# A change to a kernel

A Trainium2 kernel in Tile. Each change is traced through the code before it is run; then its result is given, and at the end why.

## The inputs

From the reference program:

~~~python
kernel_name = 'mk_adj_preln_d4_adj_128_f2ca2a'
~~~

The reference program's inputs, by name, type and shape:

~~~text
x: float32 [64, 256, 128]
adj: float32 [64, 256, 256]
L0_gnn_W: float32 [128, 128]
L0_gnn_b: float32 [128]
L1_gnn_att_w: float32 [256]
L1_gnn_att_b: float32 []
L2_gnn_W1: float32 [256, 128]
L2_gnn_b1: float32 [128]
L2_gnn_g1: float32 [128]
L2_gnn_be1: float32 [128]
L2_gnn_W2: float32 [256, 128]
L2_gnn_b2: float32 [128]
L2_gnn_g2: float32 [128]
L2_gnn_be2: float32 [128]
L3_gnn_ws0: float32 [128, 128]
L3_gnn_bs0: float32 [128]
L3_gnn_wd0: float32 [128, 128]
L3_gnn_bd0: float32 [128]
L3_gnn_wn0: float32 [128, 128]
L3_gnn_bn0: float32 [128]
L3_gnn_wu0: float32 [384, 128]
L3_gnn_bu0: float32 [128]
L3_gnn_ws1: float32 [128, 128]
L3_gnn_bs1: float32 [128]
L3_gnn_wd1: float32 [128, 128]
L3_gnn_bd1: float32 [128]
L3_gnn_wn1: float32 [128, 128]
L3_gnn_bn1: float32 [128]
L3_gnn_wu1: float32 [384, 128]
L3_gnn_bu1: float32 [128]
L3_gnn_ws2: float32 [256, 128]
L3_gnn_bs2: float32 [128]
L3_gnn_wd2: float32 [256, 128]
L3_gnn_bd2: float32 [128]
L3_gnn_wn2: float32 [256, 128]
L3_gnn_bn2: float32 [128]
L3_gnn_wu2: float32 [384, 128]
L3_gnn_bu2: float32 [128]
L3_gnn_ws3: float32 [384, 128]
L3_gnn_bs3: float32 [128]
L3_gnn_wd3: float32 [384, 128]
L3_gnn_bd3: float32 [128]
L3_gnn_wn3: float32 [384, 128]
L3_gnn_bn3: float32 [128]
L3_gnn_wu3: float32 [384, 128]
L3_gnn_bu3: float32 [128]
~~~

## The kernel

This version passes the check below. Parts that the changes do not touch are left out, as marked.

~~~python
from contextlib import ExitStack
import concourse.bass as bass
import concourse.tile as tile
from concourse import mybir
from concourse._compat import with_exitstack
from concourse.masks import make_identity
F32 = mybir.dt.float32
AF = mybir.ActivationFunctionType
ALU = mybir.AluOpType
AX = mybir.AxisListType
BF16 = mybir.dt.bfloat16
FP16 = mybir.dt.float16
P = 128
N = 256
NC = N // P
D = 128
GI = 8
GS = 4
IB, NIB = 32, 8
JB, NJB = 86, 3
NQ = P // IB
ROWS = P - IB
NT = NIB * NJB
NF = NC * NJB
CAP = 128
TB = 4
TE = 6
GAPL, GAPM, GAPE, SETL = 0.4, 0.2, 0.15, 1.0
MSGS = 4
LN_EPS = 1e-5
DEG_EPS = 1e-6
MIN_NORM = 1e-15
U_MAX = 1.0 - 2.0**-23
L2_EPS = 1e-12
SIG_MIN, SIG_MAX = -87.0, 43.0
TINY = 1e-12
def in_turn(main, side):
    got, live = [None, None], [main, side]
    while any(live):
        for n in (0, 0, 1):
            if live[n] is not None:
                try:
                    next(live[n])
                except StopIteration as e:
                    got[n], live[n] = e.value, None
    return got
class Graph:
    pass
class Clock:
    WINDOW, FED = 3.4133, 0.36
    AFTER = {"vector": 0.034, "scalar": 0.034, "gpsimd": 0.07, "tensor": 0.055, "sync": 0.06}
    SETS = {AF.Exp: "natural_log_exp_and_others", AF.Ln: "natural_log_exp_and_others"}
    SETS |= {AF.Gelu: "gelu_and_others", AF.Tanh: "gelu_and_others"}
    def __init__(self, tc):
        self.tc, self.nc = tc, tc.nc
        self.free, self.written, self.read = {}, {}, {}
        self.now = self.end = 0.0
        self.set = self.first = self.kind = self.issue = None
        self.data, self.shares, self.held = 0.0, False, [0.0, 0.0]
        self.window, self.fed, self.full = self.WINDOW, 0.0, True
    def __getattr__(self, name):
        return Engine(self, name, getattr(self.nc, name))
    def since(self, time):
        self.end = self.now = max(self.end, time)
    def cost(self, engine, name, begin, out, args, kw):
        def columns(x):
            n = 1
            for k in x.shape[1:]:
                n *= k
            return n
        n = columns(out)
        if engine == "vector":
            if name in ("tensor_reduce", "bn_stats"):
                n = columns(kw.get("in_", args[1] if len(args) > 1 else None))
            each = {"reciprocal": 0.0055, "tensor_tensor_scan": 0.002}.get(name, 0.00105)
            ends = 0.15 + 0.06 * sum(hasattr(x, "ap") and x.free_size() == 1 for x in args[2:])
            if name == "tensor_tensor" and args[1].dtype == FP16 or self.shares and name.startswith("tensor_scalar"):
                each /= 2
            elif name == "tensor_tensor_reduce":
                ends += 0.04
            ends += n * each
            return ends - 0.082, ends
        if engine == "scalar":
            func = kw.get("func", args[2] if len(args) > 2 else None)
            ends = 0.16 + n * 0.00085 + (0.04 if func else 0)
            ends += sum(0.09 for k in ("bias", "scale") if hasattr(kw.get(k), "shape"))
            if func in self.SETS and self.set != self.SETS[func]:
                self.set = self.SETS[func]
                self.tc.keep_in_program_order(self.nc.scalar.preload_act_table_set(self.set))
                ends += 1.28
            return ends - 0.1 + (0.19 if "accum_out" in kw else 0), ends + (0.2 if "accum_out" in kw else 0)
        if engine == "gpsimd":
            if len(args) > 3 and args[3] == ALU.pow:
                ends = 0.37 + 0.158 * n
            else:
                base, each = {"tensor_tensor": (0.2, 0.0021), "tensor_scalar": (0.23, 0.0031)}.get(name, (0.16, 0.0009))
                ends = base + n * each
            return ends - 0.025, ends
        if engine == "tensor":
            lhsT, rhs = ([kw.get(k, args[p]) if len(args) > p else kw[k] for p, k in ((1, "lhsT"), (2, "rhs"))])
            if name == "transpose":
                lhsT, rhs = rhs, lhsT
            rows, wide = lhsT.shape[0], columns(lhsT)
            n, kind = columns(rhs), (rows <= IB, wide <= IB)
            if name == "transpose":
                busy, ends, fed = 0.12, 0.27, 2
            elif lhsT.dtype == BF16:
                busy, ends, fed = max(0.025, n / 2400 / (4 if rows <= IB else 1)), 0.2, 1
            elif wide <= IB:
                busy, ends, fed = max(0.03, n / 600 / 4), 0.25, 4
            else:
                busy, ends, fed = max(0.22, n / 590), 0.25 + n / 800, 4
            if self.kind != kind and True in (self.kind or ()):
                busy += 0.15
            self.kind = kind
            while begin > self.window:
                self.full = self.fed > self.FED * self.WINDOW * 2400
                self.fed, self.window = 0.0, self.window + self.WINDOW
            self.fed += fed * n * rows * wide / P**2
            return (busy, ends) if self.full else (2 * busy, 1.6 * ends)
        moved = out.shape[0] * n * 1.6e-5
        return max(0.4, moved), 1.7 + moved
    def could(self, time, engine, functions, shares):
        other = functions and functions != self.set
        if shares:
            time = max(time, self.held[engine == "vector"])
        return max(time, self.free.get(engine, 0.0)) + (SETL if other else 0.0)
    fill = None
    def keep_warm(self, begin):
        lhsT, rhs, out = self.fill
        gap = begin - self.free.get("tensor", 0.0)
        n = int((gap - GAPM) / GAPE) if gap > GAPL and begin > 100 else 0
        if any(end > self.free.get("tensor", 0.0) for end, _ in self.read.get(out.name, {}).values()):
            n = 0
        for _ in range(n):
            self.tc.keep_in_program_order(
                self.nc.tensor.matmul(out, lhsT=lhsT, rhs=rhs, start=False, stop=False, skip_group_check=True)
            )
            self.fed += rhs.shape[1]
    @staticmethod
    def box(x):
        (step, n), *free = x.ap
        p, f = divmod(x.offset, step) if step else (0, x.offset)
        return x.name, (p, p + n, f, f + 1 + sum(abs(k) * (m - 1) for k, m in free))
    @staticmethod
    def shared(engine, name, ins):
        wide = [x for x in ins if x.ap[1:] and (len(x.ap) > 2 or x.ap[1][1] > 1)]
        if engine == "gpsimd":
            return bool(wide) and name in ("tensor_tensor", "tensor_copy") and max(x.free_size() for x in wide) >= P
        if engine != "vector" or any(x.name.startswith(("bank", "pagg")) for x in ins):
            return False
        if name.startswith("tensor_scalar") or name == "tensor_copy":
            return True
        two = ("tensor_tensor", "scalar_tensor_tensor", "tensor_tensor_reduce")
        return name in two and len({x.dtype for x in ins}) == 1
    @staticmethod
    def meet(a, b):
        return a[0] < b[1] and b[0] < a[1] and a[2] < b[3] and b[2] < a[3]
    def took(self, engine, name, args, kw):
        tiles = [(k, x) for k, x in (*enumerate(args), *kw.items()) if hasattr(x, "shape") and hasattr(x, "name")]
        out = kw.get("out", args[0] if args else None)
        ins = [self.box(x) for k, x in tiles if k not in (0, "out", "accum_out")]
        outs = [self.box(x) for k, x in tiles if k in (0, "out", "accum_out")]
        begin = self.now
        after = self.AFTER[engine]
        for at, of in ((self.written, ins), (self.written, outs), (self.read, outs)):
            for name_, box in of:
                for other, (end, by) in at.get(name_, {}).items():
                    if (by != engine or of is ins and engine != "tensor") and self.meet(box, other):
                        begin = max(begin, end + after)
        self.data = max(self.data, begin)
        begin = max(begin, self.free.get(engine, 0.0))
        self.shares = self.shared(engine, name, [x for k, x in tiles if k not in (0, "out", "accum_out")])
        if self.shares:
            begin = max(begin, self.held[engine == "vector"])
        self.issue = begin
        if engine == "tensor" and self.fill:
            self.keep_warm(begin)
        busy, ends = self.cost(engine, name, begin, out, args, kw)
        self.free[engine] = begin + busy
        if self.shares:
            self.held[engine == "gpsimd"] = begin + ends
        for at, of in ((self.read, ins), (self.written, outs)):
            for name_, box in of:
                at.setdefault(name_, {})[box] = begin + ends, engine
        return begin + ends
class Engine:
    def __init__(self, clock, name, engine):
        self.clock, self.name, self.engine = clock, name, engine
    def __getattr__(self, op):
        f = getattr(self.engine, op)
        def issue(*args, **kw):
            c = self.clock
            func = kw.get("func", args[2] if self.name == "scalar" and len(args) > 2 else None)
            fresh, c.fresh = not c.first, (self.name, c.SETS.get(func))
            c.end = max(c.end, c.took(self.name, op, args, kw))
            if fresh:
                c.first = *c.fresh, c.shares
            return c.tc.keep_in_program_order(f(*args, **kw))
        return issue
class Sparse:
    def __init__(self, ctx, tc, w, most):
        self.tc, self.nc, self.w, self.most = tc, tc.nc, w, most
        self.const = ctx.enter_context(tc.tile_pool(name="const", bufs=1))
        self.nc = self.clock = Clock(tc)
        self.sb = ctx.enter_context(tc.tile_pool(name="sb", bufs=2))
        psum = bass.MemoryType.PSUM
        self.free = {"ps": 7, "psa": 1}
        for name, bufs in self.free.items():
            setattr(self, name, ctx.enter_context(tc.tile_pool(name=name, bufs=bufs, space=psum)))
        self.free |= {"msg": MSGS, "pre": 3}
        self.closed = {name: [0.0] * n for name, n in self.free.items()}
    def t(self, name, shape, bufs=None, dtype=F32):
        return self.sb.tile(shape, dtype, tag=name, name=name, bufs=bufs)
    def bank(self, pool, shape=(P, NC, N)):
        yield from self.take(pool.name)
        return pool.tile(list(shape), F32, tag="bank", name="bank")
    def take(self, name):
        while not self.closed[name]:
            yield
        time = self.closed[name].pop(0)
        if time > self.clock.end:
            self.clock.since(time)
            yield
    def close(self, pool):
        self.give(pool.name)
    def give(self, name):
        self.closed[name].append(self.clock.end)
    def c(self, name, shape, dtype=F32):
        return self.const.tile(shape, dtype, tag=name, name=name)
    def column(self, name, src, out=None):
        if out is None:
            out = self.c(name, [P, 1])
        self.nc.sync.dma_start(out=out, in_=src.rearrange("(p o) -> p o", o=1))
        return out
    def row(self, name, src, out=None):
        if out is None:
            out = self.c(name, [P, src.shape[0]])
        self.nc.sync.dma_start(out=out, in_=src.rearrange("(o f) -> o f", o=1).broadcast_to([P, src.shape[0]]))
        return out
    def matrix(self, name, src, pool=None):
        k = src.shape[0] // P
        out = (pool or self.const).tile([P, k, src.shape[1]], F32, tag=name, name=name)
        self.nc.sync.dma_start(out=out, in_=src.rearrange("(k p) n -> p k n", p=P))
        return out
    def full(self, name, shape, value):
        out = self.c(name, shape)
        self.nc.vector.memset(out, value)
        return out
    def mm(self, out, pairs):
        for n, (lhsT, rhs) in enumerate(pairs):
            self.nc.tensor.matmul(out, lhsT=lhsT, rhs=rhs, start=n == 0, stop=n == len(pairs) - 1)
    def pow(self, out, base, exponent):
        self.nc.gpsimd.tensor_tensor(out, base, exponent, ALU.pow)
    def rsqrt(self, out, base, least, op=ALU.add):
        self.nc.gpsimd.tensor_scalar(out, base, least, None, op)
        self.pow(out, out, self.mhalf[:, : out.shape[1]])
    def dot(self, out, a, b):
        junk = self.t("junk", [P, D], bufs=1)
        self.nc.vector.tensor_tensor_reduce(
            out=junk, in0=a, in1=b, scale=1.0, scalar=0.0, op0=ALU.mult, op1=ALU.add, accum_out=out
        )
    @staticmethod
    def over(row, n):
        return row.rearrange("p (o d) -> p o d", o=1).to_broadcast([P, n, row.shape[1]])
    @staticmethod
    def along(col, n):
        return col.rearrange("p (k o) -> p k o", o=1).to_broadcast([P, col.shape[1], n])
    @staticmethod
    def width(j):
        return min(JB, N - j * JB)
    def ready(self, n, part):
        return self.left[part] >= n and all(self.left[other] > n - k for other, k in self.behind[part])
    def at(self, n, part):
        times = [self.when.get((other, n - k), 0.0) for other, k in [(part, 1)] + self.behind[part]]
        return max(times)
    def leave(self, n, part):
        self.left[part] = n + 1
        self.when[part, n] = self.clock.end
    def together(self, n, pieces):
        ends = []
        def piece(one):
            yield from one
            ends.append(self.clock.end)
        self.live += [[self.clock.end, n, "", piece(one), None, self.clock.end] for one in pieces]
        while len(ends) < len(pieces):
            yield
        self.clock.since(max(ends))
    def enter(self, n, old, new):
        while not self.ready(n, new):
            yield
        self.leave(n, old)
        self.clock.since(self.at(n, new))
        yield
    def setup(self):
        nc, w = self.nc, self.w
        self.ident = self.c("ident", [P, P])
        make_identity(self.tc.nc, self.ident)
        self.ones = self.full("ones", [P, P], 1.0)
        self.half = self.full("half", [P, 2 * NC], 0.5)
        self.mhalf = self.full("mhalf", [P, NT], -0.5)
        self.setup_lanes()
        self.w0 = self.matrix("w0", w["L0_gnn_W"])
        self.b0 = self.row("b0", w["L0_gnn_b"])
        self.attw = self.c("attw", [P, 2])
        self.column(None, w["L1_gnn_att_w"][D : 2 * D], self.attw[:, 0:1])
        self.column(None, w["L1_gnn_att_w"][0:D], self.attw[:, 1:2])
        self.attb = self.row("attb", w["L1_gnn_att_b"])
        self.w1 = self.matrix("w1", w["L2_gnn_W1"])
        wsum = self.c("wsum", [P, 2])
        nc.vector.tensor_reduce(wsum, self.w1, AX.X, ALU.add)
        nc.vector.tensor_scalar_mul(wsum, wsum, 1.0 / D)
        for k in range(2):
            nc.vector.tensor_scalar(self.w1[:, k, :], self.w1[:, k, :], wsum[:, k : k + 1], None, ALU.subtract)
        self.b1 = self.row("b1", w["L2_gnn_b1"])
        bsum = self.c("bsum", [P, 1])
        nc.vector.tensor_reduce(bsum, self.b1, AX.X, ALU.add)
        nc.vector.tensor_scalar_mul(bsum, bsum, -1.0 / D)
        nc.vector.tensor_scalar(self.b1, self.b1, bsum[:, 0:1], None, ALU.add)
        self.g1 = self.row("g1", w["L2_gnn_g1"])
        nc.vector.tensor_scalar_mul(self.g1, self.g1, float(D) ** 0.5)
        self.be1 = self.row("be1", w["L2_gnn_be1"])
        self.products()
        self.w2 = self.matrix("w2", w["L2_gnn_W2"])
        self.b2 = self.row("b2", w["L2_gnn_b2"])
        self.g2 = self.row("g2", w["L2_gnn_g2"])
        self.be2 = self.row("be2", w["L2_gnn_be2"])
        self.pagg = self.psa.tile([P, 2, NC, D], F32, tag="pagg", name="pagg")
        nc.vector.memset(self.pagg, 0.0)
        self.clock.fill = self.identb, self.off[:, 0], self.pagg[:, 1].rearrange("p c d -> p (c d)")
    def products(self):
        nc = self.nc
        w1, b1, g1 = self.w1, self.b1, self.g1
        turned = self.table[:, 2, 6:, :]
        pt = self.ps.tile([P, 2, D], F32, tag="bank", name="bank")
        for k in range(2):
            nc.tensor.transpose(pt[:, k, :], w1[:, k, :], self.ident)
        nc.vector.tensor_copy(turned, pt)
        col = self.c("b1col", [P, 1])
        pb = self.ps.tile([P, 4], F32, tag="bank", name="bank")
# ... lines 341 to 351 left out
        pq = self.ps.tile([P, D], F32, tag="bank", name="bank")
# ... lines 353 to 360 left out
        nc.vector.tensor_tensor(self.w1g, w1, self.over(g1, 2), ALU.mult)
    def fold(self):
        nc, w = self.nc, self.w
        self.wsd, self.bsd, self.wn, self.bu = [], [], [], []
        room = self.table.rearrange("p j i d -> p (j i d)")
        turn = 0
        def matrix(at, src):
            k = src.shape[0] // P
            out = room[:, at : at + src.shape[0]].rearrange("p (k n) -> p k n", k=k)
            nc.sync.dma_start(out=out, in_=src.rearrange("(k p) n -> p k n", p=P))
            return out
# ... lines 372 to 549 left out
        for a, of in enumerate((adj, g.adjT)):
# ... lines 551 to 570 left out
        for k, of in enumerate((g.adjT, g.adj)):
            nc.gpsimd.tensor_tensor(of, of, self.over(binv[:, k, :], NC), ALU.mult)
            yield
    def lanes(self, n, g):
# ... lines 575 to 589 left out
        at = self.t("at", [P, 2, NF])
# ... lines 591 to 610 left out
        held = self.t("held", [P, NF, CAP], bufs=1, dtype=FP16)
# ... lines 612 to 626 left out
        def block_row(i):
            c, q = divmod(i, NQ)
            rows = slice(q * IB, (q + 1) * IB)
            pr = yield from self.bank(self.ps, (P, NJB, CAP))
            for j in range(NJB):
                f = c * NJB + j
                self.mm(pr[:, j, :], [(pos[rows, f, :], own[rows, f, :])])
            yield
            nc.vector.tensor_tensor(g.hot[:, i * NJB : (i + 1) * NJB, :], pr, self.lane1, ALU.is_equal)
            yield
            self.close(self.ps)
            yield
        def targets(q):
            rows = slice(q * IB, (q + 1) * IB)
            pr = yield from self.bank(self.ps, (P, NC, NJB, IB))
            for c in range(NC):
                for j in range(NJB):
                    f = c * NJB + j
                    self.mm(pr[:, c, j, :], [(own[rows, f, :], pos[rows, f, P - IB :])])
            yield
            nc.scalar.copy(g.tgt.rearrange("p (c q j) t -> p c q j t", c=NC, q=NQ)[:, :, q, :, :IB], pr)
            yield
            self.close(self.ps)
            yield
        yield from self.together(n, [block_row(i) for i in range(NIB)] + [targets(q) for q in range(NQ)])
# ... lines 652 to 718 left out
    def layer1(self, n, g):
# ... lines 720 to 750 left out
        rows = self.t("rows", [P, 2, N])
# ... lines 752 to 761 left out
        def gate():
            for c in range(NC):
                nc.vector.tensor_scalar(z[:, c, :], ni, neg[:, c, 0:1], SIG_MAX, ALU.add, ALU.min)
                yield
            nc.scalar.activation(z, z, AF.Exp)
            yield
            nc.scalar.activation(z, z, AF.Ln, bias=1.0)
            yield
# ... lines 770 to 904 left out
        yield
    def messages(self, pre, m, rs):
        nc = self.nc
        nc.vector.tensor_tensor(m, pre, self.along(rs, D), ALU.mult)
        yield
        self.close(self.ps)
        self.give("pre")
        yield
        nc.scalar.activation(m, m, AF.Gelu)
        yield
    def squares(self, out, of):
        junk = self.t("junka", [P, N], bufs=1)[:, :D]
        self.nc.scalar.activation(junk[: of.shape[0]], of, AF.Square, accum_out=out)
    def layer2(self, n, g):
# ... lines 919 to 927 left out
        def turned():
            pt = yield from self.bank(self.ps, (P, N))
            self.mm(pt, [(self.q, hT)])
            yield
            nc.scalar.activation(t2, pt, AF.Identity, bias=self.qb)
            yield
            self.close(self.ps)
            yield
        def near_squares():
            pa = yield from self.bank(self.ps, (P, NJB, D))
            for j in range(NJB):
                w = self.width(j)
                self.mm(pa[:w, j, :], [(hT[:, j * JB : j * JB + w], self.w1[:, 0, :])])
            yield
            for j in range(NJB):
                w = self.width(j)
                self.squares(a2[:w, j : j + 1], pa[:w, j, :])
                yield
            self.close(self.ps)
            yield
        def far_squares():
            pc = yield from self.bank(self.ps, (P, NC, D + 1))
            for c in range(NC):
                self.mm(pc[:, c, :], [(hT[:, c * P : (c + 1) * P], self.w1c)])
            yield
            for c in range(NC):
                self.squares(c2[:, c : c + 1], pc[:, c, :D])
                yield
            nc.vector.scalar_tensor_tensor(c2, pc[:, :, D], self.b1sq, c2, ALU.add, ALU.add)
            yield
            self.close(self.ps)
            yield
        def diagonal():
            po = yield from self.bank(self.ps, (P, NC, D))
            for c in range(NC):
                self.mm(po[:, c, :], [(hT[:, c * P : (c + 1) * P], self.w1own)])
            yield
            nc.vector.tensor_tensor(own, po, self.over(self.b1, NC), ALU.add)
            yield
            self.close(self.ps)
            yield
            for c in range(NC):
                self.squares(var[:, NT + c : NT + c + 1], own[:, c, :])
                yield
        def sources():
            pa = yield from self.bank(self.ps, (P, NJB, D))
            for j in range(NJB):
                w = self.width(j)
                self.mm(pa[:w, j, :], [(hT[:, j * JB : j * JB + w], self.w1g[:, 0, :])])
            yield
            a = self.near
            w = self.width(NJB - 1)
            b1 = self.over(self.b1g, NJB)
            nc.vector.tensor_tensor(a[:JB, : NJB - 1], pa[:JB, : NJB - 1], b1[:JB, : NJB - 1], ALU.add)
            yield
            nc.vector.tensor_tensor(a[:w, NJB - 1], pa[:w, NJB - 1], self.b1g[:w], ALU.add)
            yield
            self.close(self.ps)
            for j in range(NJB):
                while self.gathered[j] < NC * n or not self.folded:
                    yield
                near = a[:, j].rearrange("p (o d) -> p o d", o=1).to_broadcast([ROWS, NIB, D])
                nc.sync.dma_start(out=table[:ROWS, j], in_=near)
                yield
        def targets():
            pc = yield from self.bank(self.ps, (P, NC, D))
            for c in range(NC):
                self.mm(pc[:, c, :], [(hT[:, c * P : (c + 1) * P], self.w1g[:, 1, :])])
            yield
            far = self.t("far", [P, NC * D], bufs=1)
            nc.scalar.copy(far, pc.rearrange("p c d -> p (c d)"))
            yield
            self.close(self.ps)
            while min(self.gathered) < NC * n or not self.folded:
                yield
            for q in range(NQ):
                of = self.over(far, NJB)[q * IB : (q + 1) * IB]
                rows = table[ROWS:, :, q * NC : (q + 1) * NC].rearrange("p j c d -> p j (c d)")
                nc.sync.dma_start(out=rows, in_=of)
                yield
        yield from self.together(n, [turned(), near_squares(), far_squares()])
        yield from self.enter(n, "layer2", "pairs")
        def adjacent(js):
            pt = yield from self.bank(self.ps)
            for k, j in enumerate(js):
                w = self.width(j)
                for c in range(NC):
                    nc.tensor.transpose(pt[:w, k, c * P : (c + 1) * P], g.adj[:, c, j * JB : j * JB + w], self.ident)
            yield
            for k, j in enumerate(js):
# ... lines 1018 to 1039 left out
        def far():
            for q in range(NQ):
                of = c2[q * IB : (q + 1) * IB].rearrange("p (o c) -> p o c", o=1).to_broadcast([IB, NJB, NC])
                nc.scalar.copy(entries[P - IB :, :, q::NQ, 2 * IB], of)
                yield
        yield from self.together(n, [f(js) for f in (adjacent, sums) for js in ((0, 1), (2,))] + [far()])
        g.wgt = self.t("wgt", [P, NT, IB], bufs=2)
        def entries_of(t0):
            pq = yield from self.bank(self.ps, (P, TE, 2 * IB + 1))
            for t in range(t0, t0 + TE):
                i, j = divmod(t, NJB)
                self.mm(pq[:, t - t0, :], [(g.hot[:, t, :], entries[:, j, i, :])])
            yield
            tgt = g.tgt[:, t0 : t0 + TE, :]
            nc.vector.tensor_tensor(g.wgt[:, t0 : t0 + TE, :], pq[:, :, :IB], tgt[:, :, :IB], ALU.mult)
            yield
            own2 = self.t("own2", [P, TE, IB + 1])
            nc.vector.tensor_tensor(own2, pq[:, :, IB:], tgt, ALU.mult)
            yield
            self.close(self.ps)
            nc.vector.tensor_reduce(var[:, t0 : t0 + TE], own2, AX.X, ALU.add)
            yield
        yield from self.together(n, [entries_of(t0) for t0 in range(0, NT, TE)] + [sources(), targets(), diagonal()])
        rs = self.t("rs2", [P, NT + NC])
        nc.vector.tensor_scalar(rs, var, 0.0, D * LN_EPS, ALU.max, ALU.add)
        yield
        nc.scalar.activation(rs, rs, AF.Ln)
        yield
        std = self.t("std", [P, NT])
        nc.scalar.activation(std, rs[:, :NT], AF.Exp, scale=0.5)
        yield
        nc.scalar.activation(rs, rs, AF.Exp, scale=-0.5)
        yield
        pt = yield from self.bank(self.ps, (P, P))
        nc.tensor.transpose(pt[:NT], std, self.ident)
        yield
        stdT = self.t("stdT", [NT, P])
        nc.scalar.copy(stdT, pt[:NT])
        yield
        self.close(self.ps)
        nc.sync.dma_start(out=g.hot[JB : JB + 1], in_=stdT)
        yield
        yield from self.enter(n, "pairs", "messages")
        g.sums = 0
        pagg = self.pagg[:, 0]
        def own_messages():
            for c in range(NC):
                nc.vector.scalar_tensor_tensor(
                    own[:, c, :], own[:, c, :], rs[:, NT + c : NT + c + 1], self.g1, ALU.mult, ALU.mult
                )
                yield
            nc.vector.tensor_tensor(own, own, self.over(self.be1, NC), ALU.add)
            yield
            nc.scalar.activation(own, own, AF.Gelu)
            yield
        def block_sums(c, j):
            ts = [(c * NQ + q) * NJB + j for q in range(NQ)]
            yield from self.take("pre")
            pre = yield from self.bank(self.ps, (P, TB, CAP))
            for q, t in enumerate(ts):
                self.mm(pre[:, q, :], [(g.hot[:, t, :], table[:, j, q * NC + c, :])])
            self.gathered[j] += 1
            yield
            yield from self.take("msg")
            m = self.t("msg", [P, TB, D], bufs=MSGS)
            yield from self.messages(pre, m, rs[:, ts[0] : ts[-1] + 1 : NJB])
            g.sums += 1
            for q, t in enumerate(ts):
                nc.tensor.matmul(
                    pagg[q * IB : (q + 1) * IB, c, :],
                    lhsT=g.wgt[:, t, :],
                    rhs=m[:, q, :],
                    start=g.sums == 1,
                    stop=g.sums == NC * NJB,
                    skip_group_check=True,
                )
            self.give("msg")
            yield
        yield from self.together(n, [block_sums(c, j) for j in range(NJB) for c in range(NC)] + [own_messages()])
        while not self.ready(n, "update"):
            yield
        agg = self.t("agg", [P, NC, D], bufs=1)
# ... lines 1122 to 1128 left out
        for c in range(NC):
            nc.tensor.transpose(pt[:, c * P : (c + 1) * P], agg[:, c, :], self.ident)
        yield
        aggT = self.t("aggT", [P, N], bufs=1)
# ... lines 1133 to 1154 left out
    def layer3(self, n, g):
# ... lines 1156 to 1159 left out
        for k in range(4):
            if k == 2:
                yield from self.enter(n, "layer3", "end")
            ins = {0: [0], 1: [1], 2: [2, 1], 3: [3, 1, 0]}[k]
            psd = yield from self.bank(self.ps)
# ... lines 1165 to 1173 left out
            if k < 3:
# ... lines 1175 to 1179 left out
                yield
                f.append(self.t(f"f{k + 1}", [P, N], bufs=2 if k < 2 else 1))
                nc.scalar.activation(f[-1], po, AF.Tanh, bias=self.bu[k])
                yield
                self.close(self.ps)
                yield
            else:
                po = yield from self.bank(self.ps, (P, NC, D))
                for c in range(NC):
# ... lines 1189 to 1202 left out
        yield
        nc.sync.dma_start(out=g.out.rearrange("(c p) d -> p c d", p=P), in_=xo)
        yield
    def load(self, n, g, x, adj, out):
        nc = self.nc
        g.x, g.adj, g.out = self.t("x", [P, NC, D]), self.t("adj", [P, NC, N], bufs=7), out[n]
        nc.sync.dma_start(out=g.adj, in_=adj[n].rearrange("(c p) n -> p c n", p=P))
        nc.sync.dma_start(out=g.x, in_=x[n].rearrange("(c p) d -> p c d", p=P))
        yield
    def run(self, x, adj, out, B):
        def point(one):
            at = []
            while hasattr(one, "gi_frame") and one.gi_frame:
                at.append((one.gi_code.co_name, one.gi_frame.f_lineno))
                one = one.gi_yieldfrom
            return tuple(at)
        first = {}
        layers = {
            "load": (lambda n, g: self.load(n, g, x, adj, out), "load"),
            "adjacency": (self.adjacency, "adjacency"),
            "scaled": (self.scaled, "scaled"),
            "layer0": (self.layer0, "layer0"),
            "lanes": (self.lanes, "hot"),
            "layer1": (self.layer1, "map"),
            "layer2": (self.layer2, "update"),
            "layer3": (self.layer3, "end"),
        }
        self.behind = {
            "load": [("end", 7), ("layer0", 2)],
            "adjacency": [("load", 0), ("layer0", 2), ("end", 6)],
            "scaled": [("pairs", 0)],
            "layer0": [("adjacency", 0), ("map", 3)],
            "lanes": [("load", 0), ("places", 2)],
            "places": [("hot", 2)],
            "hot": [("messages", 3), ("pairs", 3)],
# ... lines 1238 to 1242 left out
            "messages": [],
            "update": [("end", 2)],
            "layer3": [("update", 0), ("scaled", 0)],
            "end": [],
        }
        graphs = [Graph() for _ in range(B)]
        clock = self.clock
        loaded = self.load(0, graphs[0], x, adj, out)
        next(loaded)
        self.setup()
        self.left = dict.fromkeys(self.behind, 0)
        self.when = {}
        begun = dict.fromkeys(layers, 0)
        lead = {}
        live = self.live = [[clock.end, -1, "", self.fold(), None, clock.end]]
        live.append([clock.end, 0, "load", loaded, "load", clock.end])
        begun["load"] = 1
        while self.left["end"] < B:
            for name, (layer, last) in layers.items():
                n = begun[name]
                if n < B and self.ready(n, name):
                    live.append([self.at(n, name), n, name, layer(n, graphs[n]), last, self.at(n, name)])
                    begun[name] += 1
            points = [point(one[3]) for one in live]
            begin = [clock.could(one[0] + lead.get(p, 0.0), *first.get(p, (None, None, False))) for one, p in zip(live, points)]
            soon = min(begin) + 0.05
            k = min((k for k in range(len(live)) if begin[k] <= soon), key=lambda k: (live[k][1], begin[k]))
            one = live[k]
            clock.now, clock.end = min(one[0], one[5]), one[0]
            clock.data = 0.0
            clock.first = clock.issue = None
            over = next(one[3], live) is live
            if clock.first:
                first[points[k]] = clock.first
                lead[points[k]] = clock.data - one[0]
                one[5] = clock.issue
            else:
                one[5] = clock.end
            one[0] = max(clock.end, one[0] + 0.02)
            if over:
                clock.end = one[0]
                live.remove(one)
                if one[4]:
                    self.leave(one[1], one[4])
class Dense:
    def __init__(self, ctx, tc, w):
        self.tc, self.nc, self.w = tc, tc.nc, w
        self.const = ctx.enter_context(tc.tile_pool(name="const", bufs=1))
        self.sb = ctx.enter_context(tc.tile_pool(name="sb", bufs=2))
        self.pair = ctx.enter_context(tc.tile_pool(name="pair", bufs=1))
        self.big = ctx.enter_context(tc.tile_pool(name="big", bufs=2))
        self.ps = ctx.enter_context(tc.tile_pool(name="ps", bufs=4, space=bass.MemoryType.PSUM))
        self.psr = ctx.enter_context(tc.tile_pool(name="psr", bufs=2, space=bass.MemoryType.PSUM))
        self.setup()
    def t(self, name, shape, pool=None, bufs=None):
        return (pool or self.sb).tile(shape, F32, tag=name, name=name, bufs=bufs)
    def kept(self, name, shape):
        return self.t(name, shape, bufs=1)
    def bank(self):
        return self.ps.tile([P, NC, N], F32, tag="bank", name="bank")
    def c(self, name, shape):
        return self.const.tile(shape, F32, tag=name, name=name)
    def column(self, name, src):
        out = self.c(name, [P, 1])
        self.nc.sync.dma_start(out=out, in_=src.rearrange("(p o) -> p o", o=1))
        return out
    def row(self, name, src, out=None):
        if out is None:
            out = self.c(name, [P, src.shape[0]])
        self.nc.sync.dma_start(out=out, in_=src.rearrange("(o f) -> o f", o=1).broadcast_to([P, src.shape[0]]))
        return out
    def matrix(self, name, src):
        k = src.shape[0] // P
        out = self.c(name, [P, k, src.shape[1]])
        self.nc.sync.dma_start(out=out, in_=src.rearrange("(k p) n -> p k n", p=P))
        return out
    def full(self, name, shape, value):
        out = self.c(name, shape)
        self.nc.vector.memset(out, value)
        return out
    def setup(self):
# ... lines 1324 to 1329 left out
        self.w0 = self.matrix("w0", w["L0_gnn_W"])
        self.b0 = self.row("b0", w["L0_gnn_b"])
        self.attw = self.c("attw", [P, 2])
        nc.sync.dma_start(out=self.attw[:, 0:1], in_=w["L1_gnn_att_w"][0:D].rearrange("(p o) -> p o", o=1))
        nc.sync.dma_start(out=self.attw[:, 1:2], in_=w["L1_gnn_att_w"][D : 2 * D].rearrange("(p o) -> p o", o=1))
        self.attb = self.row("attb", w["L1_gnn_att_b"])
        self.w1 = self.matrix("w1", w["L2_gnn_W1"])
        wsum = self.c("wsum", [P, 2])
# ... lines 1338 to 1342 left out
        pb = self.bank()
        nc.tensor.matmul(pb[:, 0, 0:1], lhsT=self.ones[:, :P], rhs=self.b1, start=True, stop=True)
        nc.vector.scalar_tensor_tensor(self.b1, pb[:, 0, 0:1], -1.0 / D, self.b1, ALU.mult, ALU.add)
        self.g1 = self.column("g1", w["L2_gnn_g1"])
# ... lines 1347 to 1369 left out
    def mm(self, out, pairs):
        for n, (lhsT, rhs) in enumerate(pairs):
            self.nc.tensor.matmul(out, lhsT=lhsT, rhs=rhs, start=n == 0, stop=n == len(pairs) - 1)
    def pow(self, out, base, exponent):
        self.nc.gpsimd.tensor_tensor(out, base, exponent, ALU.pow)
    def rsqrt(self, out, x, tmp):
        nc = self.nc
        nc.scalar.activation(out, x, AF.Sqrt)
        yield
        nc.vector.reciprocal(out, out)
        yield
        nc.gpsimd.tensor_tensor(tmp, x, out, ALU.mult)
        yield
        nc.vector.scalar_tensor_tensor(tmp, tmp, -0.5, out, ALU.mult, ALU.mult)
        nc.vector.scalar_tensor_tensor(out, tmp, 1.5, out, ALU.add, ALU.mult)
    def normalize(self, out, x, relu=False):
        nc = self.nc
        part = self.t("lnpart", [P, NC, 8])
# ... lines 1388 to 1402 left out
        for c in range(NC):
            if relu:
                nc.vector.tensor_scalar(out[:, c, :D], out[:, c, :D], rs[:, c : c + 1], 0.0, ALU.mult, ALU.max)
            else:
                nc.vector.tensor_scalar_mul(out[:, c, :D], out[:, c, :D], rs[:, c : c + 1])
    def pre_norm(self, x, ones=False):
        nc = self.nc
        h = self.t("h1" if ones else "h", [P, NC, D + ones])
        if ones:
            nc.vector.memset(h[:, :, D:], 1.0)
        yield from self.normalize(h, x, relu=True)
# ... lines 1414 to 1421 left out
    def spread(self, out, cols):
        for c, col in enumerate(cols):
            self.mm(out[:, c * P : (c + 1) * P], [(col.to_broadcast([P, P]), self.ident)])
# ... lines 1425 to 1456 left out
    def layer1(self, x, adjT):
        nc = self.nc
        F = NC * N
# ... lines 1460 to 1599 left out
    def dot(self, out, a, b, junk):
        self.nc.vector.tensor_tensor_reduce(
            out=junk, in0=a, in1=b, scale=1.0, scalar=0.0, op0=ALU.mult, op1=ALU.add, accum_out=out
        )
# ... lines 1604 to 1637 left out
    def layer2_messages(self, adj_rows, front):
# ... lines 1639 to 1642 left out
        def summed(i0, z, ab):
            for g in range(GI):
                self.dot(agg[:, i0 + g : i0 + g + 1], z[:, g, :], ab[:, g, :], junk)
                if g % 2:
                    yield
        before = None
        for i0 in range(0, N, GI):
# ... lines 1650 to 1652 left out
            for g0 in range(0, GI, GS):
                pr = self.psr.tile([P, GS, N], F32, tag="pr", name="pr")
# ... lines 1655 to 1666 left out
    def layer2_tail(self, front, agg):
# ... lines 1668 to 1685 left out
        return xo
    def inverse_norms(self, rows, name):
        nc = self.nc
        s = self.t("l2s", [P, NC])
# ... lines 1690 to 1704 left out
    def layer3(self, x, adj, adjT, rinv, cinv):
# ... lines 1706 to 1745 left out
        return xo
    def load(self, b, x, adj, x_dram, adj_dram):
        self.nc.sync.dma_start(out=x, in_=x_dram[b].rearrange("(c p) d -> p c d", p=P))
        self.nc.sync.dma_start(out=adj, in_=adj_dram[b].rearrange("(c p) n -> p c n", p=P))
# ... lines 1750 to 1765 left out
    def messages(self, b, adj_dram, front):
        def adj_rows(i0):
            return adj_dram[b, i0 : i0 + GI, :].rearrange("(o g) n -> o g n", o=1).broadcast_to([P, GI, N])
        return self.layer2_messages(adj_rows, front[0])
    def tail(self, b, out, front, agg):
        x = yield from self.layer2_tail(front[0], agg)
        x = yield from self.layer3(x, *front[1])
        self.nc.sync.dma_start(out=out[b].rearrange("(c p) d -> p c d", p=P), in_=x)
@with_exitstack
def net_kernel(ctx: ExitStack, tc: tile.TileContext, ins, out: bass.AP):
    x, adj = ins["x"], ins["adj"]
    B = x.shape[0]
    nc = tc.nc
    kept = ctx.enter_context(tc.tile_pool(name="kept", bufs=1))
    most = kept.tile([P, NF], F32, tag="most", name="most")
# ... lines 1781 to 1783 left out
    one = kept.tile([P, 2], F32, tag="one", name="one")
    nc.vector.tensor_reduce(one[:, 0:1], most, AX.X, ALU.max)
    nc.gpsimd.partition_all_reduce(one[:, 1:2], one[:, 0:1], P, bass.bass_isa.ReduceOp.max)
    over = kept.tile([P, 1], mybir.dt.int32, tag="over", name="over")
# ... lines 1788 to 1798 left out
_INS = ["x", "adj", "L0_gnn_W", "L0_gnn_b", "L1_gnn_att_w", "L1_gnn_att_b"]
_INS += [f"L2_gnn_{n}" for n in ("W1", "b1", "g1", "be1", "W2", "b2", "g2", "be2")]
_INS += [f"L3_gnn_{n}{i}" for i in range(4) for n in ("ws", "bs", "wd", "bd", "wn", "bn", "wu", "bu")]
def kernel(**inputs):
# ... lines 1803 to 1806 left out
    arrays, args = {}, {}
    for name in _INS:
        a = _np.atleast_1d(_np.ascontiguousarray(inputs[name]))
        arrays[f"in_{name}_dram"] = a
        args[name] = nc.dram_tensor(f"in_{name}_dram", a.shape, mybir.dt.from_np(a.dtype), kind="ExternalInput").ap()
    out = nc.dram_tensor("out_0_dram", inputs["x"].shape, F32, kind="ExternalOutput").ap()
# ... lines 1813 to 1817 left out
~~~

## The check

Each version is built for the chip and then run in the instruction-level simulator with its race detector on. The run must end, and the outputs must be finite and agree with the reference within bounds. A version can fail by a data race, a semaphore race, a deadlock, NaN or inf, wrong values, a read of memory that it has not written, or a refusal by the build. The simulator fills memory that was never written with NaN and refuses most reads of bytes that still belong to an earlier tile. Tile gives a tile its slot at its first write; tiles of one tag take their slots in the order in which the code first writes them, while other ready work may be reordered; a deadlock over slots is found when the kernel is built.

## Change 1, to the kernel above

~~~diff
--- before.py
+++ after.py
@@ -25,6 +25,7 @@
 CAP = 128
 TB = 4
 TE = 6
+PERIOD = 53.0
 GAPL, GAPM, GAPE, SETL = 0.4, 0.2, 0.15, 1.0
 MSGS = 4
 LN_EPS = 1e-5
@@ -57,6 +58,7 @@
         self.now = self.end = 0.0
         self.set = self.first = self.kind = self.issue = None
         self.data, self.shares, self.held = 0.0, False, [0.0, 0.0]
+        self.row = None
         self.window, self.fed, self.full = self.WINDOW, 0.0, True
     def __getattr__(self, name):
         return Engine(self, name, getattr(self.nc, name))
@@ -88,12 +90,14 @@
                 self.set = self.SETS[func]
                 self.tc.keep_in_program_order(self.nc.scalar.preload_act_table_set(self.set))
                 ends += 1.28
-            return ends - 0.1 + (0.19 if "accum_out" in kw else 0), ends + (0.2 if "accum_out" in kw else 0)
+            if "accum_out" in kw:
+                return ends - 0.01, ends + 0.2
+            return max(ends - 0.1, 0.21), ends
         if engine == "gpsimd":
             if len(args) > 3 and args[3] == ALU.pow:
                 ends = 0.37 + 0.158 * n
             else:
-                base, each = {"tensor_tensor": (0.2, 0.0021), "tensor_scalar": (0.23, 0.0031)}.get(name, (0.16, 0.0009))
+                base, each = {"tensor_tensor": (0.27, 0.0021), "tensor_scalar": (0.31, 0.0031)}.get(name, (0.16, 0.0009))
                 ends = base + n * each
             return ends - 0.025, ends
         if engine == "tensor":
@@ -101,27 +105,40 @@
             if name == "transpose":
                 lhsT, rhs = rhs, lhsT
             rows, wide = lhsT.shape[0], columns(lhsT)
-            n, kind = columns(rhs), (rows <= IB, wide <= IB)
+            n = columns(rhs)
             if name == "transpose":
-                busy, ends, fed = 0.12, 0.27, 2
+                busy, ends, fed = 0.11, 0.27, 2
             elif lhsT.dtype == BF16:
-                busy, ends, fed = max(0.025, n / 2400 / (4 if rows <= IB else 1)), 0.2, 1
+                busy, ends, fed = max(0.025, n / 2400), 0.2, 1
+                if rows <= IB:
+                    row, self.row = self.row, self.box(lhsT)[1][0]
+                    busy = 0.055 if self.row == row and n > IB else 0.025 if self.row == row else 0.012
             elif wide <= IB:
                 busy, ends, fed = max(0.03, n / 600 / 4), 0.25, 4
             else:
                 busy, ends, fed = max(0.22, n / 590), 0.25 + n / 800, 4
-            if self.kind != kind and True in (self.kind or ()):
-                busy += 0.15
-            self.kind = kind
             while begin > self.window:
                 self.full = self.fed > self.FED * self.WINDOW * 2400
                 self.fed, self.window = 0.0, self.window + self.WINDOW
             self.fed += fed * n * rows * wide / P**2
             return (busy, ends) if self.full else (2 * busy, 1.6 * ends)
-        moved = out.shape[0] * n * 1.6e-5
-        return max(0.4, moved), 1.7 + moved
-    def could(self, time, engine, functions, shares):
+        within = args[1] if len(args) > 1 else kw["in_"]
+        moved = max(out.shape[0] * n * 1.6e-5, 0.4 if "dram" in within.name else 0.62)
+        return moved, 1.6 + moved
+    @staticmethod
+    def tiling(name, args, kw):
+        lhsT, rhs = [kw.get(k, args[p]) if len(args) > p else kw[k] for p, k in ((1, "lhsT"), (2, "rhs"))]
+        if name == "transpose":
+            return False, False
+        return lhsT.shape[0] <= IB, lhsT.free_size() <= IB
+    def turn(self, kind):
+        if kind is None or self.kind is None or kind == self.kind:
+            return 0.0
+        return (0.095 if True in kind else 0.0) + (0.14 if True in self.kind else 0.0)
+    def could(self, time, engine, functions, shares, kind=None):
         other = functions and functions != self.set
+        if engine == "tensor":
+            return max(time, self.free.get(engine, 0.0) + self.turn(kind))
         if shares:
             time = max(time, self.held[engine == "vector"])
         return max(time, self.free.get(engine, 0.0)) + (SETL if other else 0.0)
@@ -173,6 +190,9 @@
         self.shares = self.shared(engine, name, [x for k, x in tiles if k not in (0, "out", "accum_out")])
         if self.shares:
             begin = max(begin, self.held[engine == "vector"])
+        if engine == "tensor":
+            begin = max(begin, self.free.get(engine, 0.0) + self.turn(self.tiling(name, args, kw)))
+            self.kind = self.tiling(name, args, kw)
         self.issue = begin
         if engine == "tensor" and self.fill:
             self.keep_warm(begin)
@@ -193,9 +213,11 @@
             c = self.clock
             func = kw.get("func", args[2] if self.name == "scalar" and len(args) > 2 else None)
             fresh, c.fresh = not c.first, (self.name, c.SETS.get(func))
-            c.end = max(c.end, c.took(self.name, op, args, kw))
+            end = c.took(self.name, op, args, kw)
+            if self.name != "sync":
+                c.end = max(c.end, end)
             if fresh:
-                c.first = *c.fresh, c.shares
+                c.first = *c.fresh, c.shares, c.kind if self.name == "tensor" else None
             return c.tc.keep_in_program_order(f(*args, **kw))
         return issue
 class Sparse:
@@ -208,7 +230,7 @@
         self.free = {"ps": 7, "psa": 1}
         for name, bufs in self.free.items():
             setattr(self, name, ctx.enter_context(tc.tile_pool(name=name, bufs=bufs, space=psum)))
-        self.free |= {"msg": MSGS, "pre": 3}
+        self.free |= {"msg": MSGS, "pre": 3, "own2": 2}
         self.closed = {name: [0.0] * n for name, n in self.free.items()}
     def t(self, name, shape, bufs=None, dtype=F32):
         return self.sb.tile(shape, dtype, tag=name, name=name, bufs=bufs)
@@ -278,14 +300,18 @@
         self.left[part] = n + 1
         self.when[part, n] = self.clock.end
     def together(self, n, pieces):
+        yield from self.begun(n, pieces)
+    def begun(self, n, pieces):
         ends = []
         def piece(one):
             yield from one
             ends.append(self.clock.end)
-        self.live += [[self.clock.end, n, "", piece(one), None, self.clock.end] for one in pieces]
-        while len(ends) < len(pieces):
-            yield
-        self.clock.since(max(ends))
+        self.live += [[self.clock.end, n, "", piece(one), None, self.clock.end, None, None] for one in pieces]
+        def joined():
+            while len(ends) < len(pieces):
+                yield
+            self.clock.since(max(ends))
+        return joined()
     def enter(self, n, old, new):
         while not self.ready(n, new):
             yield
@@ -1053,13 +1079,16 @@
             tgt = g.tgt[:, t0 : t0 + TE, :]
             nc.vector.tensor_tensor(g.wgt[:, t0 : t0 + TE, :], pq[:, :, :IB], tgt[:, :, :IB], ALU.mult)
             yield
+            yield from self.take("own2")
             own2 = self.t("own2", [P, TE, IB + 1])
             nc.vector.tensor_tensor(own2, pq[:, :, IB:], tgt, ALU.mult)
             yield
             self.close(self.ps)
             nc.vector.tensor_reduce(var[:, t0 : t0 + TE], own2, AX.X, ALU.add)
-            yield
-        yield from self.together(n, [entries_of(t0) for t0 in range(0, NT, TE)] + [sources(), targets(), diagonal()])
+            self.give("own2")
+            yield
+        filled = self.begun(n, [sources(), targets()])
+        yield from self.together(n, [entries_of(t0) for t0 in range(0, NT, TE)] + [diagonal()])
         rs = self.t("rs2", [P, NT + NC])
         nc.vector.tensor_scalar(rs, var, 0.0, D * LN_EPS, ALU.max, ALU.add)
         yield
@@ -1079,6 +1108,7 @@
         self.close(self.ps)
         nc.sync.dma_start(out=g.hot[JB : JB + 1], in_=stdT)
         yield
+        yield from filled
         yield from self.enter(n, "pairs", "messages")
         g.sums = 0
         pagg = self.pagg[:, 0]
@@ -1216,6 +1246,8 @@
                 at.append((one.gi_code.co_name, one.gi_frame.f_lineno))
                 one = one.gi_yieldfrom
             return tuple(at)
+        def due(one):
+            return one[1] * PERIOD - tail.get(one[6], 0.0)
         first = {}
         layers = {
             "load": (lambda n, g: self.load(n, g, x, adj, out), "load"),
@@ -1254,27 +1286,33 @@
         self.when = {}
         begun = dict.fromkeys(layers, 0)
         lead = {}
-        live = self.live = [[clock.end, -1, "", self.fold(), None, clock.end]]
-        live.append([clock.end, 0, "load", loaded, "load", clock.end])
+        tail, begun_at = {}, {}
+        live = self.live = [[clock.end, -1, "", self.fold(), None, clock.end, None, None]]
+        live.append([clock.end, 0, "load", loaded, "load", clock.end, None, None])
         begun["load"] = 1
         while self.left["end"] < B:
             for name, (layer, last) in layers.items():
                 n = begun[name]
                 if n < B and self.ready(n, name):
-                    live.append([self.at(n, name), n, name, layer(n, graphs[n]), last, self.at(n, name)])
+                    live.append([self.at(n, name), n, name, layer(n, graphs[n]), last, self.at(n, name), None, None])
                     begun[name] += 1
-            points = [point(one[3]) for one in live]
-            begin = [clock.could(one[0] + lead.get(p, 0.0), *first.get(p, (None, None, False))) for one, p in zip(live, points)]
+            for one in live:
+                if one[6] is None:
+                    one[6] = point(one[3])
+                    one[7] = lead.get(one[6], 0.0), first.get(one[6], (None, None, False))
+            begin = [clock.could(one[0] + one[7][0], *one[7][1]) for one in live]
             soon = min(begin) + 0.05
-            k = min((k for k in range(len(live)) if begin[k] <= soon), key=lambda k: (live[k][1], begin[k]))
+            k = min((k for k in range(len(live)) if begin[k] <= soon), key=lambda k: (due(live[k]), begin[k]))
             one = live[k]
+            p, one[6] = one[6], None
+            begun_at.setdefault(one[1], []).append((p, one[0]))
             clock.now, clock.end = min(one[0], one[5]), one[0]
             clock.data = 0.0
             clock.first = clock.issue = None
             over = next(one[3], live) is live
             if clock.first:
-                first[points[k]] = clock.first
-                lead[points[k]] = clock.data - one[0]
+                first[p] = clock.first
+                lead[p] = clock.data - one[0]
                 one[5] = clock.issue
             else:
                 one[5] = clock.end
@@ -1284,6 +1322,9 @@
                 live.remove(one)
                 if one[4]:
                     self.leave(one[1], one[4])
+                    if one[4] == "end":
+                        for p, time in begun_at.pop(one[1]):
+                            tail[p] = clock.end - time
 class Dense:
     def __init__(self, ctx, tc, w):
         self.tc, self.nc, self.w = tc, tc.nc, w
~~~

### Trace

1. Hunks in order.
 - `PERIOD = 53.0` and `self.row = None`: Python values only.
 - `cost`: new time estimates for scalar, gpsimd, tensor and DMA. It reads `self.box(lhsT)` and `within.name`, and touches no buffer.
 - `tiling`, `turn`, `could(..., kind=None)` and the tensor branch in `took`: they move modelled begin times and `self.kind`.
 - `Engine.issue`: DMA ends no longer raise `c.end`, and `c.first` grows to four fields.
 - `self.free |= {... "own2": 2}`: a new counter.
 - `together` becomes a wrapper of `begun`, whose list entries have eight fields.
 - `entries_of`: `take("own2")` and `give("own2")` around tag `own2`. `sources()` and `targets()` start through `filled`, which is joined after the `stdT` DMA.
 - `run`: cached points, a `due` priority, and `begun_at`/`tail` bookkeeping.

2. Does the estimator code raise during the build? `tiling` evaluates `kw.get(k, args[p]) if len(args) > p else kw[k]`. `matmul(out, lhsT=..., rhs=...)` has one positional argument, so it takes `kw[k]`. `transpose(pt, in, ident)` has three, so it takes `args[1]` and `args[2]`. The old `cost` used the same expression with an extra list. The result is a pair of booleans in both returns, so `True in kind` is legal; `None` is filtered first.

3. `lhsT.free_size()` is a new call on stationary operands such as `self.q`. The old `cost` already calls `x.free_size()` on vector arguments from position 2, among them whole tiles such as `c2` as `args[3]` in `far_squares`. `box` already reads `.ap` and `.offset` of every operand, so `box(lhsT)[1][0]` is a partition number. For `pos[rows, f, :]` with q=0, 1 and 3 it is 0, 32 and 96. No exception is visible here.

4. DMA branch: all printed calls pass `in_=`, so `within = kw["in_"]`. It reads `within.name` without the `hasattr` filter of `took`. DRAM sources are views of `dram_tensor("in_..._dram").ap()`, the same kind of object as the SBUF views whose `x.name` `box` reads. That a DRAM view carries its tensor's name is likely but not printed. It leaves a small residue.

5. `c.first = *c.fresh, c.shares, c.kind if ... else None` parses as a four-tuple. `could(time, *four)` fills engine, functions, shares and kind. The default `(None, None, False)` fills three and leaves kind `None`. Both call forms match the signature.

6. Dropping DMA ends from `c.end`: can an instruction now read data before its DMA lands? `clock.end` decides the order of emission and modelled release times, not the real waits. The real waits come from the framework's access tracking; `keep_in_program_order` pins the order. The written data stays tracked, so a late DMA costs time only.

7. Scheduler entries. `self.live += [[... None, None]]` mutates the list that `run` names `live`. Every creator printed has eight fields: fold, loaded, layers and pieces. `one[6]` is filled before `due` reads it, and reset to `None` once the entry is chosen; a generator's point changes only when advanced. `begun_at.pop(n)` at "end" finds graph n, which has many entries by then. Graph -1 (fold) stays in the dictionary and is harmless. The local dictionary `begun` does not shadow the method `self.begun`.

8. Can a polling entry starve the others under `due`? A poll sets `one[0] = max(clock.end, one[0] + 0.02)`, so it rises by 0.02 each turn. If its point's remembered engine is busy until T, its begin stays at T until `one[0]` passes T, then rises. After finitely many turns it exceeds `min(begin) + 0.05`, and the waited-for entry runs. There is no livelock.

9. `together`/`begun`: `begun` has no `yield` of its own, so calling it adds the pieces at once and returns the unstarted `joined()`. For `filled`, `len(pieces)` is 2 and `ends` collects in the closure. When joined late with both ended, it makes no yield and goes on. `together` yields from the returned generator as before.

10. The `own2` counter: NT=24 and TE=6 give t0=0, 6, 12, 18, four pieces, while the `sb` pool has bufs=2. First two pieces: `take` pops a 0.0 each and their multiplies write the two slots. Third piece: `closed["own2"]` is empty, so it yields, holding its `ps` bank. Does a holder need anything the third holds? After its `yield`, a holder only closes `ps`, emits the reduce and calls `give`. It takes no bank, so the third proceeds. The fourth (t0=18) behaves alike. The reduce, the last read of `own2`, is emitted before `give`, so a third first write always follows a release. If the second holder finishes first, its slot is the free one, and slots come from a free pool. Counts return to 2 for the next graph.

11. `filled`: who needs the table, and when? The `sources` DMAs to `table[:ROWS, j]` and the `targets` DMAs to `table[ROWS:, ...]` must be emitted before `block_sums` reads `table[:, j, q * NC + c, :]`. `yield from filled` stands before `enter(n, "pairs", "messages")`, which closes that read. Code now running earlier (`rs`, `std`, `stdT`, the row into `g.hot[JB : JB + 1]`) reads `var`, whose writers `entries_of` and `diagonal` are still joined. `own` from `diagonal` is joined too.

12. Overwrite of the table: `sources` of graph n waits for `gathered[j] >= NC * n`. For n=0 that is 0; for n=1 it is 2, both c of block j of graph 0; for n=5 it is 10. The increment follows the emission of the reading matmuls, so the DMA waits only on earlier instructions. The fold's use of the table is held off by `self.folded`, untouched.

13. Single buffers `near` and `far`: could graph n+1 reach them while graph n's pieces run? Pairs n+1 needs `left["pairs"] > n`, set in `enter` after `filled`. Both are finished by then. `pt` for `std` takes a bank while `sources` may be polling. `sources` and `targets` close their banks before they poll, so nothing holds a bank against it.

14. Two-slot tags under the new priority, which lets graph n+k's early parts overtake graph n. `rs2` and `wgt`: pairs n+2 needs pairs n+1 left, which needs messages n left, so the third tile follows the last read in messages. `x`: load n has `("layer0", 2)` behind it. `adj` with bufs=7: `("end", 7)`. `f1`/`f2` with bufs 2: only layer3 and end overlap, one graph each. `f3` is first written after entering "end". `aggT` and `agg` belong to update, one graph at a time. Tiles of lanes, layer1, `sums` and the middle of `behind` are partly left out and cannot be closed here.

15. PSUM: the `pagg` accumulation still sets `start=g.sums == 1` in the first block emitted, for all four quadrants. Later blocks find cleared bits and overwrite, as the Trainium skill's PSUM page describes for one first_mm per bank and quadrant. More or fewer fill matmuls from `keep_warm` write only `pagg[:, 1]`, disjoint columns, without `start`. Row-tiled products with different `rows` go to separate `bank` tiles, so changed interleaving puts no two row tiles in one live `bank` tile.

16. Weighing: no numerical operation changes; emission order does, and one gate is added. The riskiest new access is the table fill running beside the `rs`/`std` chain; `yield from filled` before `enter` closes it. The remaining risk is a slot cycle in an unseen part that the old priority happened to avoid, then an attribute error in the cost model. The forecast is a pass.

Verdict before the run: it passes the check (chance of passing: 83 in 100).

### Result

The version passed the check. It also gave the right result on a Trainium2 chip.

## Why change 1 passed

A near version deadlocked:

~~~text
DeadlockException: Deadlock detected!
Tile own2_3494 (needed by I-3495, InstTensorTensor from kernel.py::221) is waiting for a slot of tag 'own2' (without tag= or offset=, a tile's tag is its name) of pool 'sb' (bufs=2); all of that tag's slots are held by own2_3383, own2_3486.
If the tiles on a line above must be live at the same time, raise bufs= for their tag or give some of them another tag.
  line 1852, in kernel: with tile.TileContext(nc) as tc:
~~~

From that version to this one:

~~~diff
--- before.py
+++ after.py
@@ -231,5 +231,5 @@
         for name, bufs in self.free.items():
             setattr(self, name, ctx.enter_context(tc.tile_pool(name=name, bufs=bufs, space=psum)))
-        self.free |= {"msg": MSGS, "pre": 3}
+        self.free |= {"msg": MSGS, "pre": 3, "own2": 2}
         self.closed = {name: [0.0] * n for name, n in self.free.items()}
     def t(self, name, shape, bufs=None, dtype=F32):
@@ -1080,4 +1080,5 @@
             nc.vector.tensor_tensor(g.wgt[:, t0 : t0 + TE, :], pq[:, :, :IB], tgt[:, :, :IB], ALU.mult)
             yield
+            yield from self.take("own2")
             own2 = self.t("own2", [P, TE, IB + 1])
             nc.vector.tensor_tensor(own2, pq[:, :, IB:], tgt, ALU.mult)
@@ -1085,4 +1086,5 @@
             self.close(self.ps)
             nc.vector.tensor_reduce(var[:, t0 : t0 + TE], own2, AX.X, ALU.add)
+            self.give("own2")
             yield
         filled = self.begun(n, [sources(), targets()])
~~~

The easiest place to break is tag `own2`. Four `entries_of` pieces (`NT` 24, `TE` 6) share a pool with `bufs=2`, and the changed costs and the `due` key decide how they interleave. Each piece writes `own2`, yields, and only later issues the `tensor_reduce` that reads it last.

The near version lacked the gate. Its message says that `own2_3494`, needed by I-3495, an InstTensorTensor, waits for a slot while `own2_3383` and `own2_3486` hold both. Likely I-3495 is a third piece's `nc.vector.tensor_tensor(own2, ...)`, emitted before the reduce of either holder. Emission goes through `keep_in_program_order`, so a later reduce on the same engine cannot overtake the write that waits for its slot.

Here `yield from self.take("own2")` starts from two counts, and `self.give("own2")` comes after the reduce is emitted. A third first write is therefore always emitted behind the reduce that frees a slot. A waiting piece keeps its `ps` bank, but a holder needs no further bank, so it can finish.

The kernel before the change also lacked this gate. Likely its old costs and the key `(live[k][1], begin[k])` happened to give a safe order; no printed line guaranteed one. The rule comes from the code and the message: with pinned order on one engine, a slot's release must be emitted before the first write that needs that slot.

The trace in hindsight. Step 10 decided it: it counted four pieces against two slots and placed the reduce before `give`.

Step 2 is false in "with an extra list": the old expression was the same single list inside extra parentheses.

Step 15 is false in "Later blocks find cleared bits and overwrite": of six blocks one starts, the first block of the other `c` overwrites, and the remaining four accumulate.

Step 16 ranks the table fill as the riskiest access; the near run shows that the `own2` slots were the place that broke.

The pass settles step 4's doubt over `within.name`, and shows that no slot cycle arose in this build. Step 14 rested partly on left-out lines of `lanes`, `layer1`, `sums` and `run`; step 4 assumed that a DRAM view has a name.

To carry over. When a change reorders the emission of interleaved generators whose instructions are kept in program order, count the live tiles of each tag against `bufs`, and check that each slot's last read is emitted before the first write that needs the slot.
